# A change to a kernel

A Trainium2 kernel in Tile for eight cores. Each change is traced through the code before it is run; then its result is given, and at the end why.

## The inputs

From the reference program:

~~~python
kernel_name = 'mk_seq_preln_d2_jaxref_r4_616591'
~~~

The reference program's inputs, by name, type and shape, before any split over the cores:

~~~text
L0_attn_x: bfloat16 [4, 512, 1024]
L0_ffn_W_base: bfloat16 [1024, 1024]
L0_ffn_b_base: bfloat16 [1024]
L0_ffn_W_gate: bfloat16 [8, 1024]
L0_ffn_A: bfloat16 [8, 16, 1024]
L0_ffn_B: bfloat16 [8, 1024, 16]
L1_attn_wq_a: bfloat16 [256, 1024]
L1_attn_q_a_ln_w: bfloat16 [256]
L1_attn_wq_b: bfloat16 [4096, 256]
L1_attn_wkv_a: bfloat16 [128, 1024]
L1_attn_kv_a_ln_w: bfloat16 [64]
L1_attn_wkv_b: bfloat16 [6144, 64]
L1_attn_wo: bfloat16 [1024, 4096]
L1_ffn_W: bfloat16 [1024, 1024]
L1_ffn_b: bfloat16 [1024]
L1_ffn_A: bfloat16 [8, 16, 1024]
L1_ffn_B: bfloat16 [8, 1024, 16]
L1_ffn_router_W: bfloat16 [8, 1024]
L1_ffn_router_b: bfloat16 [8]
~~~

## The kernel

This version passes the check below.

~~~python
import contextlib
import math
import ml_dtypes
import numpy as np
import concourse.bass as bass
from concourse import mybir
from concourse.libnrt import PhysicalAddress
from concourse.replica_groups import get_dma_mask_from_physical, logical_to_physical_core_id
BF = mybir.dt.bfloat16
FH = mybir.dt.float16
F32 = mybir.dt.float32
I32 = mybir.dt.int32
ACT = mybir.ActivationFunctionType
ALU = mybir.AluOpType
AX = mybir.AxisListType
C4 = 11
GROUP = [list(range(8))]
SM_SCALE = 128 ** -0.5 * (0.1 * math.log(128.0) + 1.0) ** 2
W8 = ("core_a", "core_b", "hbm")
def input_shard_spec():
    return {
        "L0_ffn_W_base": (W8, None),
        "L0_ffn_W_gate": (None, W8),
        "L0_ffn_A": (None, None, W8),
        "L0_ffn_B": (None, W8, None),
        "L1_attn_wq_a": (None, W8),
        "L1_attn_wkv_a": (None, W8),
        "L1_attn_wq_b": (W8, None),
        "L1_attn_wkv_b": (W8, None),
        "L1_attn_wo": (None, W8),
        "L1_ffn_W": (W8, None),
        "L1_ffn_A": (None, None, W8),
        "L1_ffn_B": (None, W8, None),
        "L1_ffn_router_W": (None, W8),
    }
def _rope_tables():
    dim, base, factor = 64, 10000.0, 128.0
    def corr(r):
        return dim * math.log(2048 / (r * 2 * math.pi)) / (2 * math.log(base))
    low = max(math.floor(corr(32.0)), 0)
    high = min(math.ceil(corr(1.0)), dim - 1)
    hi = high + 0.001 if low == high else float(high)
    ramp = np.clip((np.arange(dim // 2, dtype=np.float32) - low) / (hi - low), 0.0, 1.0)
    keep = 1.0 - ramp
    extra = 1.0 / base ** (np.arange(0, dim, 2, dtype=np.float32) / dim)
    inv = extra / factor * (1.0 - keep) + extra * keep
    fr = np.outer(np.arange(512, dtype=np.float32), inv)
    emb = np.concatenate([fr, fr], -1)
    return np.cos(emb).astype(np.float32), np.sin(emb).astype(np.float32)
def _tables():
    p = np.arange(128)
    pairs = [(n, m) for n in range(4) for m in range(n, 4)]
    selg = np.zeros((128, 10, 64), np.float32)
    for k, (n, m) in enumerate(pairs):
        for lh in range(2):
            for c in {n * 4 + m, m * 4 + n}:
                selg[lh * 64:(lh + 1) * 64, k, lh * 32 + c] = 1.0
    perm = np.zeros((64, 64), np.float32)
    for j in range(32):
        perm[2 * j, j] = 1.0
        perm[2 * j + 1, j + 32] = 1.0
    rot = np.concatenate([-perm[:, 32:], perm[:, :32]], 1)
    pm = np.zeros((128, 192), np.float32)
    pm[:64, :64] = np.eye(64)
    pm[64:, 64:128] = perm
    pm[64:, 128:] = rot
    cb = np.concatenate([np.eye(128), pm, selg.reshape(128, 640)], 1).astype(ml_dtypes.bfloat16)
    m64 = np.zeros((128, 4, 16), np.float32)
    par = np.zeros((128, 128), np.float32)
    for i in range(128):
        h, q = i // 16, i % 16
        m64[i, h // 2, q] = 1.0
        par[i, (h % 2) * 64:(h % 2) * 64 + 64] = 1.0
    selr = np.zeros((128, 16), np.float32)
    selr[p, p % 16] = 1.0
    ch = np.concatenate([np.eye(128), m64.reshape(128, 64), par, selr], 1).astype(np.float16)
    pair = np.zeros((128, 128), np.float32)
    pair[p, p % 64] = 0.5
    pair[p, p % 64 + 64] = 0.5
    i2 = np.zeros((128, 2), np.float32)
    i2[:2] = np.eye(2)
    cf = np.concatenate([pair, i2], 1).astype(np.float32)
    cos, sin = _rope_tables()
    pf = np.zeros((8, 128, 386), np.float32)
    mk = np.zeros((8, 128, 128), np.float32)
    q = p % 16
    for r in range(8):
        pos = np.tile(8 * np.arange(64) + r, 2)
        pf[r, :64, 0:128] = 1.0
        pf[r, 64:, 0:128] = cos[pos].T
        pf[r, :64, 128:256] = sin[pos].T
        pf[r, 64:, 128:256] = sin[pos].T
        pf[r, :, 256:320] = cos[pos]
        pf[r, :, 320:384] = sin[pos]
        inr = ((pos >= 179) & (pos < 511)).astype(np.float32)
        for n2 in range(2):
            pf[r, n2 * 64:(n2 + 1) * 64, 384 + n2] = inr[:64]
        for rk in range(8):
            for ck in range(16):
                bad = (ck > q) | ((ck == q) & (rk > r))
                mk[r, :, rk * 16 + ck] = np.where(bad, 1e30, 0.0)
    return cb, ch, cf, pf, mk.astype(ml_dtypes.bfloat16)
def kernel(tc, ins, outs):
    nc = tc.nc
    out = outs[0]
    pid = nc.partition_id()
    cb_np, ch_np, cf_np, pf_np, mk_np = _tables()
    cb_d, ch_d, cf_d = nc.inline_tensor(cb_np, "tab_cb"), nc.inline_tensor(ch_np, "tab_ch"), nc.inline_tensor(cf_np, "tab_cf")
    pf_d, mk_d = nc.inline_tensor(pf_np, "tab_pf"), nc.inline_tensor(mk_np, "tab_mk")
    V, S, G, T = nc.vector, nc.scalar, nc.gpsimd, nc.tensor
    def bc(ap, shape):
        return ap.to_broadcast(shape)
    with tc.sbuf_pool(name="keep", bufs=1) as kp, tc.psum_pool(name="ps", bufs=2) as ps, \
            tc.sbuf_pool(name="wk", bufs=2) as wk:
        def ps_s():
            return ps.tile([128, 512], F32, name="s", tag="s", bufs=3)
        def ps_a(shape, dt):
            return ps.tile(shape, dt, name="a", tag="a")
        def ps_o(shape, dt=F32):
            return ps.tile(shape, dt, name="o", tag="o", bufs=1)
        def ps_f(shape, dt=F32):
            return ps.tile(shape, dt, name="f", tag="f", bufs=2)
        def c4(dt, cols, name):
            return wk.tile([128, cols], dt, name=name, tag="c4", bufs=C4)
        gr = kp.tile([128, 1024], FH, name="gr")
        w0 = kp.tile([128, 8, 1288], BF, name="w0")
        qa = kp.tile([128, 8, 448], BF, name="qa")
        wq = kp.tile([128, 8, 2, 768], FH, name="wq")
        wov = kp.tile([128, 8, 2, 1024], FH, name="wov")
        w1 = kp.tile([128, 8, 1288], BF, name="w1")
        kall = kp.tile([128, 2, 8, 128], FH, name="kall")
        rall = kp.tile([2, 2, 8, 8], F32, name="rall")
        e16 = kp.tile([128, 8192], BF, name="e16")
        won = e16[:, 0:4096].rearrange("p (b v) -> p b v", b=8)
        woT = e16[:, 4096:8192].rearrange("p (h d) -> p h d", h=4)
        yall = [e16[:].rearrange("p (r d) -> p r d", r=8),
                wq[:].rearrange("p r a f -> p (r a f)")[:, 0:8192].bitcast(BF).rearrange("p (r d) -> p r d", r=8)]
        kp2 = [gr[:].rearrange("p (a k) -> p a k", a=8), w0[:].rearrange("p r f -> p (r f)")[:, 4096:5120].bitcast(FH).rearrange("p (a k) -> p a k", a=8)]
        oT = w0[:].rearrange("p r f -> p (r f)")[:, 0:4096].bitcast(FH).rearrange("p (t h k) -> p t h k", t=2, h=16)
        cb = kp.tile([128, 960], BF, name="cb")
        ch = kp.tile([128, 336], FH, name="ch")
        cf = kp.tile([128, 130], F32, name="cf")
        pf = kp.tile([128, 386], F32, name="pf")
        mk = kp.tile([128, 128], BF, name="mk")
        x = kp.tile([128, 2, 1024], F32, name="x")
        idb, pmx, selg = cb[:, 0:128], cb[:, 128:320], cb[:, 320:960].rearrange("p (k c) -> p k c", k=10)
        idh, m64, par = ch[:, 0:128], ch[:, 128:192], ch[:, 192:320]
        selr, pairm, id2 = ch[:, 320:336], cf[:, 0:128], cf[0:2, 128:130]
        cosq, sinq, cosk, sink = pf[:, 0:128], pf[:, 128:256], pf[:, 256:320], pf[:, 320:384]
        def rsqrt(dst, src, eps, k):
            q_ = wk.tile([128, 4, 4], F32, name="rsq", bufs=6)
            v, y, a, z = (q_[:, j, 0:k] for j in range(4))
            V.tensor_scalar(v, src, eps, 256.0, op0=ALU.add, op1=ALU.mult)
            V.tensor_scalar(y.bitcast(I32), v.bitcast(I32), -0.5, 1597463007.0, op0=ALU.mult, op1=ALU.add)
            for src_, dst_, cst in ((y, z, 3.0), (z, dst, 12.0)):
                if k == 1:
                    V.scalar_tensor_tensor(a, v, src_, src_, op0=ALU.mult, op1=ALU.mult)
                else:
                    V.tensor_tensor(a, v, src_, op=ALU.mult)
                    V.tensor_tensor(a, a, src_, op=ALU.mult)
                V.scalar_tensor_tensor(dst_, a, cst, src_, op0=ALU.subtract, op1=ALU.mult)
        with tc.collective(replica_groups=GROUP, sems=14,
                           shared_outs=[t[:] for t in (gr, w0, qa, wq, wov, w1, kall, rall, e16)]) as cc:
            sems = list(cc.sems)
            def bcast(k, dst, src, pat):
                inc = cc.remote_dma_broadcast_einops(dst, src, remote_sem=sems[k], repeat=pat)
                cc.wait_inc(sems[k], inc, acquire=[dst])
            xA = c4(BF, 2048, "xA")[:].rearrange("p (n l) -> p n l", n=4)
            xB = c4(BF, 2048, "xB")[:].rearrange("p (t l) -> p t l", t=2)
            xv = ins["L0_attn_x"].rearrange("b (c r) l -> r c b l", r=8)[bass.ds(pid, 1)].rearrange("o c b l -> (o c) b l")
            for lh in range(2):
                (nc.sync, nc.scalar)[lh].dma_start(out=xA[lh * 64:(lh + 1) * 64], in_=xv[:, :, lh * 512:(lh + 1) * 512])
            warm = kp.tile([1, 1], F32, name="warm")
            G.memset(warm[:], 0.0)
            S.activation(warm[:], warm[:], ACT.Exp)
            nc.sync.dma_start(out=cf[:], in_=cf_d[:, :])
            nc.sync.dma_start(out=cb[:], in_=cb_d[:, :])
            nc.sync.dma_start(out=ch[:], in_=ch_d[:, :])
            n0 = c4(BF, 1664, "n0")
            n1 = c4(BF, 1536, "n1")
            n2_ = c4(BF, 2048, "n2")
            W0n, A0n, B0n, qan, kan = n0[:, 0:1024], n0[:, 1024:1152], n0[:, 1152:1280], n0[:, 1280:1536], n0[:, 1536:1664]
            W1n, A1n, B1n, gn = n1[:, 0:1024], n1[:, 1024:1152], n1[:, 1152:1280], n1[0:8, 1280:1536]
            qbn, qrhs, wvn = n2_[:, 0:1024], n2_[:, 1024:1792], n2_[:, 1792:2048]
            qan, gn = qan.rearrange("p (b d) -> p b d", b=2), gn.rearrange("p (b d) -> p b d", b=2)
            qbn, qrhs, wvn = qbn.rearrange("p (h d) -> p h d", h=4), qrhs.rearrange("p (h d) -> p h d", h=4), wvn.rearrange("p (h d) -> p h d", h=4)
            nc.sync.dma_start(out=W0n, in_=ins["L0_ffn_W_base"][:, :])
            nc.sync.dma_start(out=A0n, in_=ins["L0_ffn_A"].rearrange("e r d -> (e r) d"))
            nc.sync.dma_start(out=gn[:, 0], in_=ins["L0_ffn_W_gate"][:, :])
            nc.sync.dma_start(out=gn[:, 1], in_=ins["L1_ffn_router_W"][:, :])
            xvt = xv.rearrange("c (t n) l -> c n t l", n=2)
            for k in range(2):
                nc.sync.dma_start(out=xB[k * 64:(k + 1) * 64], in_=xvt[:, k])
            G.memset(qrhs, 0.0)
            wkvb = ins["L1_attn_wkv_b"].rearrange("(h p) d -> p h d", p=192)
            nc.sync.dma_start(out=qrhs[0:64, :, 0:64], in_=wkvb[0:64])
            nc.sync.dma_start(out=wvn, in_=wkvb[64:192])
            qw16 = kp.tile([128, 2], BF, name="qw16")
            nc.sync.dma_start(out=qw16[:], in_=ins["L1_attn_q_a_ln_w"].rearrange("(b p) -> p b", p=128))
            nc.sync.dma_start(out=won, in_=ins["L1_attn_wo"].rearrange("(b p) v -> p b v", p=128))
            bia = kp.tile([1, 2, 1024], BF, name="bia")
            nc.sync.dma_start(out=bia[:, 0], in_=ins["L0_ffn_b_base"][:].unsqueeze(0))
            nc.sync.dma_start(out=bia[:, 1], in_=ins["L1_ffn_b"][:].unsqueeze(0))
            nc.sync.dma_start(out=pf[:], in_=pf_d[bass.ds(pid, 1)].rearrange("o p f -> (o p) f"))
            nc.sync.dma_start(out=mk[:], in_=mk_d[bass.ds(pid, 1)].rearrange("o p f -> (o p) f"))
            kw16 = kp.tile([128, 64], BF, name="kw16")
            nc.sync.dma_start(out=kw16[:], in_=ins["L1_attn_kv_a_ln_w"][:].unsqueeze(0).to_broadcast([128, 64]))
            rb16 = kp.tile([2, 8], BF, name="rb16")
            nc.sync.dma_start(out=rb16[:], in_=ins["L1_ffn_router_b"][:].unsqueeze(0).to_broadcast([2, 8]))
            nc.sync.dma_start(out=W1n, in_=ins["L1_ffn_W"][:, :])
            nc.sync.dma_start(out=A1n, in_=ins["L1_ffn_A"].rearrange("e r d -> (e r) d"))
            nc.sync.dma_start(out=B1n.rearrange("p (e r) -> p e r", e=8), in_=ins["L1_ffn_B"].rearrange("e o r -> o e r"))
            rb8 = kp.tile([2, 8], F32, name="rb8")
            G.tensor_scalar(rb8[:], rb16[:], 0.125, None, op0=ALU.mult)
            win = kp.tile([128, 2], FH, name="win")
            G.tensor_copy(win[:], pf[:, 384:386])
            for h in range(4):
                G.tensor_copy(qrhs[64:128, h, 64:192], pmx[64:128, 64:192])
            ones = kp.tile([1, 128], BF, name="ones")
            G.memset(ones[:], 1.0)
            lhz = kall[:].rearrange("p t r k -> p (t r k)")[:, 0:512]
            V.memset(lhz, 0.0)
            def keep_warm(n, src):
                pz = ps_s()
                for _ in range(n):
                    T.matmul(pz[:], src[:, 0:128], src, start=True, stop=True, skip_group_check=True)
            keep_warm(12, lhz)
            ET = mybir.EngineType
            whole = contextlib.ExitStack()
            whole.enter_context(tc.manual_schedule(engines={ET.Pool}))
            early = contextlib.ExitStack()
            early.enter_context(tc.manual_schedule(engines={ET.PE}))
            st = wk.tile([128, 4, 6], F32, name="st", bufs=1)
            mv = wk.tile([128, 4, 2], F32, name="mv", bufs=1)
            me = wk.tile([128, 4, 2], F32, name="me", bufs=1)
            jk = wk.tile([128, 512], FH, name="jk", tag="pp", bufs=4)
            for n in (2, 3):
                S.activation(jk[:], xA[:, n], ACT.Identity, scale=1.0 / 512, accum_out=me[:, n, 0:1])
                S.activation(jk[:], xA[:, n], ACT.Square, scale=512.0 ** -0.5, accum_out=me[:, n, 1:2])
            nc.scalar.dma_start(out=B0n.rearrange("p (e r) -> p e r", e=8), in_=ins["L0_ffn_B"].rearrange("e o r -> o e r"))
            nc.scalar.dma_start(out=qan, in_=ins["L1_attn_wq_a"].rearrange("(b p) d -> p b d", p=128))
            nc.scalar.dma_start(out=kan, in_=ins["L1_attn_wkv_a"][:, :])
            nc.scalar.dma_start(out=qbn, in_=ins["L1_attn_wq_b"].rearrange("(h p) d -> p h d", p=128))
            for n in range(2):
                V.bn_stats(st[:, n], xA[:, n])
                V.bn_aggr(mv[:, n], st[:, n])
            V.tensor_copy(me[:, 0:2, 0], mv[:, 0:2, 0])
            V.tensor_tensor(me[:, 0:2, 1], mv[:, 0:2, 0], mv[:, 0:2, 0], op=ALU.mult)
            V.tensor_tensor(me[:, 0:2, 1], me[:, 0:2, 1], mv[:, 0:2, 1], op=ALU.add)
            pst = ps_o([128, 8])
            T.matmul(pst[:], pairm, me[:].rearrange("p n k -> p (n k)"), start=True, stop=True)
            keep_warm(7, cb[:, 320:832])
            mr = wk.tile([128, 4, 2], F32, name="mr", bufs=1)
            V.tensor_copy(mr[:], pst[:].rearrange("p (n k) -> p n k", k=2))
            m2 = wk.tile([128, 4], F32, name="m2", bufs=1)
            V.tensor_tensor(m2[:], mr[:, :, 0], mr[:, :, 0], op=ALU.mult)
            V.tensor_tensor(m2[:], mr[:, :, 1], m2[:], op=ALU.subtract)
            rsqrt(mr[:, :, 1], m2[:], 1e-5, 4)
            V.scalar_tensor_tensor(m2[:], mr[:, :, 0], -1.0, mr[:, :, 1], op0=ALU.mult, op1=ALU.mult)
            hA = c4(FH, 2048, "hA")[:].rearrange("p (n l) -> p n l", n=4)
            psg = ps_o([64, 512])
            prods = []
            for n in range(3, -1, -1):
                w = 4 - n
                if n < 2:
                    S.activation(hA[:, n], xA[:, n], ACT.Identity, scale=mr[:, n, 1:2], bias=m2[:, n:n + 1])
                else:
                    V.tensor_scalar(hA[:, n], xA[:, n], mr[:, n, 0:1], mr[:, n, 1:2], op0=ALU.subtract, op1=ALU.mult)
                prod = c4(FH, 2048, "prod")[:].rearrange("p (j l) -> p j l", j=4)
                for j0 in range(0, w, 2):
                    j1 = min(j0 + 2, w) if n == 0 else w
                    if j0 < 2 or n == 0:
                        (G if n == 3 else V).tensor_tensor(prod[:, j0:j1], bc(hA[:, n:n + 1], [128, j1 - j0, 512]), hA[:, n + j0:n + j1], op=ALU.mult)
                base = sum(4 - j for j in range(n))
                prods.append([(selg[:, base + j], prod[:, j]) for j in range(w)])
            early.close()
            early.enter_context(tc.manual_schedule(engines={ET.PE, ET.DVE, ET.Activation}))
            mms = prods[1] + prods[2] + prods[0] + prods[3]
            for k, (sel_, prod_) in enumerate(mms):
                T.matmul(psg[:], sel_, prod_, start=(k == 0), stop=(k == 9))
            gs = wk.tile([128, 1024], FH, name="gs", tag="pp", bufs=4)
            for lh in range(2):
                S.activation(gs[0:16, lh * 512:(lh + 1) * 512], psg[lh * 32:lh * 32 + 16], ACT.Copy, scale=512.0 ** -0.5)
            bcast(0, gr[:], gs[0:16, :], "R p f -> S (R p) f")
            hT = c4(FH, 2048, "hT")[:].rearrange("p (a j n c) -> p a j n c", a=2, j=4, n=4)
            for j in range(4):
                pt = ps_a([128, 4, 2, 64], FH)
                for n in range(4):
                    T.transpose(pt[:, n].rearrange("p a c -> p (a c)"), hA[:, n, j * 128:(j + 1) * 128], idh)
                S.copy(hT[:, :, j].rearrange("p a n c -> p n a c"), pt[:])
            s1 = c4(BF, 1288, "s1")
            pt = ps_a([128, 1024], BF)
            for b in range(8):
                T.transpose(pt[:, b * 128:(b + 1) * 128], W0n[:, b * 128:(b + 1) * 128], idb)
            S.copy(s1[:, 0:1024], pt[:])
            pt = ps_a([128, 1024], BF)
            T.transpose(pt[:, 0:128], B0n, idb)
            T.transpose(pt[:, 128:256], A0n, idb)
            T.transpose(pt[:, 256:264], gn[:, 0], idb[0:8, 0:8])
            T.transpose(pt[:, 264:272], gn[:, 1], idb[0:8, 0:8])
            V.tensor_copy(s1[:, 1024:1288], pt[:, 0:264])
            bcast(1, w0[:], s1[:, 0:1288], "R p f -> S p R f")
            s5 = c4(BF, 1288, "s5")
            V.tensor_copy(s5[:, 1280:1288], pt[:, 264:272])
            s2 = c4(BF, 448, "s2")
            pt = ps_a([128, 1024], BF)
            for b in range(2):
                T.transpose(pt[:, b * 128:(b + 1) * 128], qan[:, b], idb)
            S.copy(s2[:, 0:256], pt[:, 0:256])
            pk = ps_a([128, 192], F32)
            T.matmul(pk[:], kan, pmx, start=True, stop=True)
            V.tensor_copy(s2[:, 256:448], pk[:])
            bcast(2, qa[:], s2[:], "R p f -> S p R f")
            qw = kp.tile([128, 2], F32, name="qw")
            V.tensor_scalar(qw[:], qw16[:], -SM_SCALE, None, op0=ALU.mult)
            def prep_wq():
                s3 = c4(FH, 1536, "s3")[:].rearrange("p (a f) -> p a f", a=2)
                for lb in range(2):
                    pq, pr_ = ps_s(), ps_a([128, 256], F32)
                    for h in range(4):
                        lw = qbn[:, h, lb * 128:(lb + 1) * 128]
                        T.matmul(pq[:, h * 128:(h + 1) * 128], lw, qrhs[:, h, 0:128], start=True, stop=True)
                        T.matmul(pr_[:, h * 64:64 + h * 64], lw, qrhs[:, h, 128:192], start=True, stop=True)
                    S.activation(s3[:, lb, 0:512], pq[:], ACT.Copy, scale=qw[:, lb:lb + 1])
                    S.activation(s3[:, lb, 512:768], pr_[:], ACT.Copy, scale=qw[:, lb:lb + 1])
                bcast(3, wq[:], s3, "R p a f -> S p R a f")
            s4_, WT = [], {}
            def prep_wov_t(h, copy=True):
                pt = WT[h] = (ps_f if h < 2 else ps_a)([128, 1024], BF)
                for b in range(8):
                    T.transpose(pt[:, b * 128:(b + 1) * 128], won[:, b, h * 128:(h + 1) * 128], idb)
                if copy:
                    prep_wov_c(h)
            def prep_wov_c(h):
                S.copy(woT[:, h], WT[h][:])
            def prep_wov_m(pr, *halves):
                if pr == 0:
                    s4_.append(c4(FH, 2048, "s4")[:].rearrange("p (a f) -> p a f", a=2))
                for half in halves:
                    po = ps_f([128, 512])
                    for hh in range(2):
                        T.matmul(po[hh * 64:(hh + 1) * 64, :], wvn[:, pr * 2 + hh],
                                 woT[:, pr * 2 + hh, half * 512:(half + 1) * 512], start=True, stop=True)
                    S.copy(s4_[0][:, pr, half * 512:(half + 1) * 512], po[:])
            def prep_w1():
                pt = ps_a([128, 1024], BF)
                for b in range(8):
                    T.transpose(pt[:, b * 128:(b + 1) * 128], W1n[:, b * 128:(b + 1) * 128], idb)
                S.copy(s5[:, 0:1024], pt[:])
                pt = ps_a([128, 1024], BF)
                T.transpose(pt[:, 0:128], B1n, idb)
                T.transpose(pt[:, 128:256], A1n, idb)
                V.tensor_copy(s5[:, 1024:1280], pt[:, 0:256])
            pg = ps_o([128, 8, 16])
            for b in range(8):
                T.matmul(pg[:, b], gr[:, b * 128:(b + 1) * 128], selr, start=True, stop=True)
            gv = pg[:].rearrange("p b (m n) -> p b n m", m=4)
            mx = wk.tile([128, 8, 4], F32, name="mx", bufs=1)
            V.tensor_reduce(mx[:], gv, axis=AX.X, op=ALU.max)
            e = wk.tile([128, 2, 8, 16], F32, name="e", bufs=1)
            em = lambda k: e[:, k].rearrange("p b (m n) -> p b m n", m=4)
            en = lambda k: e[:, k].rearrange("p b (m n) -> p b n m", m=4)
            V.tensor_tensor(em(0), pg[:].rearrange("p b (m n) -> p b m n", m=4), bc(mx[:].unsqueeze(2), [128, 8, 4, 4]), op=ALU.subtract)
            S.activation(e[:, 0], e[:, 0], ACT.Exp)
            prep_wq()
            se = wk.tile([128, 8, 4], F32, name="se", bufs=1)
            V.tensor_reduce(se[:], en(0), axis=AX.X, op=ALU.add)
            V.reciprocal(se[:], se[:])
            V.tensor_tensor(em(1), em(0), bc(se[:].unsqueeze(2), [128, 8, 4, 4]), op=ALU.mult)
            V.tensor_scalar(e[:, 1, :, 0:16:5], e[:, 1, :, 0:16:5], 1.0, None, op0=ALU.add)
            P2 = wk.tile([128, 8, 16, 2], FH, name="P2", bufs=1)
            for d in range(2):
                V.tensor_copy(P2[:, :, :, d], e[:, 1])
            prep_wov_t(0)
            prep_wov_t(1)
            hTv = hT.rearrange("p a j n c -> p (a j) n c")
            st0 = [wk.tile([128, 2, 6], F32, name="lnst", bufs=4) for _ in range(2)]
            PM = []
            for b in range(8):
                if b % 4 == 0:
                    PM.append([ps_s() if b == 0 else ps_f([128, 512]) for t in range(2)])
                    for t in range(2):
                        T.matmul(PM[-1][t][:], idb, xB[:, t, b * 128:b * 128 + 512], start=True, stop=False, skip_group_check=True)
                bb, pm_ = b % 4, PM[b // 4]
                tmp = wk.tile([128, 1024], FH, name="tmp", tag="pp", bufs=4)
                (G if b == 3 else V).tensor_tensor(tmp[:].rearrange("p (m n c d) -> p (m n) c d", m=4, n=4, d=2).rearrange("p (m n) c d -> p m n (c d)", m=4).rearrange("p m n (c d) -> p m n c d", d=2),
                                bc(P2[:, b].rearrange("p (m n) d -> p m n d", m=4).unsqueeze(3), [128, 4, 4, 32, 2]),
                                bc(hTv[:, b].unsqueeze(2), [128, 4, 4, 64]).rearrange("p m n (c d) -> p m n c d", d=2), op=ALU.mult)
                tv = tmp[:].rearrange("p (m t k) -> p m t k", m=4, t=2)
                for t in range(2):
                    for m in range(4):
                        T.matmul(pm_[t][:, bb * 128:(bb + 1) * 128], tv[:, m, t], idh, start=False, stop=(m == 3), skip_group_check=True)
            def msg_out(t, b2):
                V.bn_stats(st0[t][:, b2], PM[b2][t][:])
                S.copy(x[:, t, b2 * 512:(b2 + 1) * 512], PM[b2][t][:])
            prep_wov_t(2, False)
            prep_wov_t(3, False)
            keep_warm(7, cb[:, 320:832])
            msg_out(0, 0)
            prep_wov_c(2)
            msg_out(0, 1)
            prep_wov_c(3)
            def norm_stats(ts, s_):
                k_ = len(ts)
                mv_ = wk.tile([128, 4, 2], F32, name="lnmv", bufs=4)
                for j, t in enumerate(ts):
                    V.bn_aggr(mv_[:, j * 2:j * 2 + 2, 0], s_[t][:])
                rsqrt(mv_[:, 0:k_, 1], mv_[:, 1:k_ * 2:2, 0], 1e-5, k_)
                V.scalar_tensor_tensor(mv_[:, 2:2 + k_, 1], mv_[:, 0:k_ * 2:2, 0], -1.0, mv_[:, 0:k_, 1], op0=ALU.mult, op1=ALU.mult)
                return [(mv_[:, j * 2:j * 2 + 1, 0], mv_[:, j:j + 1, 1], mv_[:, 2 + j:3 + j, 1]) for j in range(k_)]
            def norm_apply(t, sc):
                lt = c4(FH, 2048, "lnh")
                S.activation(lt[:, 640:1024], x[:, t, 640:1024], ACT.Identity, scale=sc[1], bias=sc[2])
                V.tensor_scalar(lt[:, 0:640], x[:, t, 0:640], sc[0], sc[1], op0=ALU.subtract, op1=ALU.mult)
                return lt
            def transpose_h(h_, hT_):
                p0, p1 = ps_a([128, 5, 128], FH), ps_a([128, 3, 128], FH)
                for b_ in range(8):
                    T.transpose(p0[:, b_] if b_ < 5 else p1[:, b_ - 5], h_[:, b_ * 128:(b_ + 1) * 128], idh)
                V.tensor_copy(hT_[:, 0:5], p0[:])
                S.copy(hT_[:, 5:8], p1[:])
            def layer_norm_b(lt):
                h_, hT_ = lt[:, 0:1024], lt[:, 1024:2048].rearrange("p (b k) -> p b k", b=8)
                transpose_h(h_, hT_)
                return hT_
            st_ = {}
            def ffn0_gate(t, h1):
                pl = ps_o([128, 136])
                for b in range(8):
                    T.matmul(pl[:], h1[:, b], w0[:, b, 1152:1288], start=(b == 0), stop=(b == 7))
                st_[t] = [pl]
            def ffn0_route(t):
                pl, = st_[t]
                lg = wk.tile([128, 4, 8], F32, name="lg", bufs=4)
                lg0, m8, ge, rw = (lg[:, j] for j in range(4))
                V.tensor_copy(lg0, pl[:, 128:136])
                V.max(m8, lg0)
                V.tensor_scalar(ge, lg0, m8[:, 1:2], None, op0=ALU.is_ge)
                V.tensor_scalar(lg0, lg0, m8[:, 0:1], None, op0=ALU.subtract)
                S.activation(lg0, lg0, ACT.Exp)
                V.tensor_tensor(rw, lg0, ge, op=ALU.mult)
                sm = wk.tile([128, 1], F32, name="sm", bufs=4)
                V.tensor_reduce(sm[:], rw, axis=AX.X, op=ALU.add)
                V.reciprocal(sm[:], sm[:])
                V.tensor_scalar(rw, rw, sm[:], None, op0=ALU.mult)
                tw = wk.tile([128, 2, 128], FH, name="tw")
                V.tensor_tensor(tw[:, 0].rearrange("p (e r) -> p e r", e=8), pl[:, 0:128].rearrange("p (e r) -> p e r", e=8),
                                bc(rw.unsqueeze(2), [128, 8, 16]), op=ALU.mult)
                st_[t] = [tw]
            F0 = {}
            def ffn0_base(t, half, b0, b1, h1):
                if b0 == 0:
                    F0[t, half] = ps_s()
                    T.matmul(F0[t, half][:], ones[:], bia[:, 0, half * 512:(half + 1) * 512], start=True, stop=False)
                for b in range(b0, b1):
                    T.matmul(F0[t, half][:], h1[:, b], w0[:, half * 4:half * 4 + 4, b * 128:(b + 1) * 128], start=False, stop=False)
            def ffn0_mix(t):
                tw, = st_[t]
                pt = ps_a([128, 128], FH)
                T.transpose(pt[:], tw[:, 0], idh)
                S.copy(tw[:, 1], pt[:])
            def ffn0_lora(t, half):
                T.matmul(F0[t, half][:], st_[t][0][:, 1], w0[:, half * 4:half * 4 + 4, 1024:1152], start=False, stop=True)
            def ffn0_out(t, half):
                hs = slice(half * 512, (half + 1) * 512)
                V.tensor_tensor(x[:, t, hs], F0[t, half][:], x[:, t, hs], op=ALU.add)
                V.bn_stats(st1[t][:, half], x[:, t, hs])
            def lat_mm(h2):
                pl = ps_f([128, 448])
                for b in range(8):
                    T.matmul(pl[:], h2[:, b], qa[:, b], start=(b == 0), stop=(b == 7))
                return pl
            def lat_a(t, pl):
                k1 = wk.tile([128, 2, 64], F32, name="k1", bufs=1)
                V.tensor_tensor(k1[:, 0], pl[:, 320:384], cosk, op=ALU.mult)
                V.tensor_tensor(k1[:, 1], pl[:, 384:448], sink, op=ALU.mult)
                ss = wk.tile([128, 4], F32, name="ss")
                sj = wk.tile([128, 256], FH, name="sj", bufs=1)
                S.activation(sj[:, 0:64], pl[:, 256:320], ACT.Square, scale=1.0 / 8, accum_out=ss[:, 0:1])
                S.activation(sj[:], pl[:, 0:256], ACT.Square, scale=1.0 / 16, accum_out=ss[:, 1:2])
                nat = wk.tile([128, 384], FH, name="nat", bufs=1)
                V.tensor_tensor(nat[:, 64:128], k1[:, 0], k1[:, 1], op=ALU.add)
                rsqrt(ss[:, 2:4], ss[:, 0:2], 1e-6, 2)
                V.scalar_tensor_tensor(nat[:, 0:64], pl[:, 256:320], ss[:, 2:3], kw16[:], op0=ALU.mult, op1=ALU.mult)
                S.activation(nat[:, 128:384], pl[:, 0:256], ACT.Copy, scale=ss[:, 3:4])
                st_[2 + t] = nat
            LK = {}
            def send_keys(t):
                bcast(6 + t, kall[:, t], LK[t][:, 0], "R p f -> S p R f")
            def lat_b(t):
                nat = st_[2 + t]
                lat = wk.tile([128, 3, 128], FH, name="lat")
                pk_, pt = ps_o([128, 128], FH), ps_a([128, 2, 128], FH)
                T.transpose(pk_[:], nat[:, 0:128], idh)
                V.tensor_copy(lat[:, 0], pk_[:])
                LK[t] = lat
                if t == 0:
                    send_keys(0)
                for j in range(2):
                    T.transpose(pt[:, j], nat[:, (j + 1) * 128:(j + 2) * 128], idh)
                S.copy(lat[:, 1:3], pt[:])
                return lat[:, 1:3]
            def queries(t, hg, ql):
                qt = c4(FH, 2048, "qt")
                q = qt[:, 0:1024].rearrange("p (a h q) -> p h a q", a=8, h=8)
                t2 = qt[:, 1024:1536]
                v = lambda ap, n: ap.rearrange("p (h a q) -> p h a q", h=n, a=8)
                b4 = lambda ap, n: bc(ap.rearrange("p (a q) -> p a q", a=8).unsqueeze(1), [128, n, 8, 16])
                hold = {}
                def main_pe(rr):
                    pq = hold[rr] = ps_f([128, 512])
                    for h in range(4):
                        for lb in range(2):
                            T.matmul(pq[:, h * 128:(h + 1) * 128], wq[:, hg * 2 + rr, lb, h * 128:(h + 1) * 128], ql[:, lb], start=(lb == 0), stop=(lb == 1))
                def main_v(rr):
                    V.tensor_tensor(q[:, rr * 4:rr * 4 + 4], v(hold[rr][:], 4), b4(cosq, 4), op=ALU.mult)
                def rot_pe():
                    pq = hold[2] = ps_f([128, 512])
                    for k in range(4):
                        for lb in range(2):
                            T.matmul(pq[:, k * 128:(k + 1) * 128], wq[:, hg * 2 + k // 2, lb, 512 + k % 2 * 128:640 + k % 2 * 128], ql[:, lb], start=(lb == 0), stop=(lb == 1))
                def rot_v():
                    V.tensor_tensor(v(t2, 4), v(hold[2][:], 4), b4(sinq, 4), op=ALU.mult)
                def add(rr):
                    for k in range(2):
                        dst = q[64:128, rr * 4 + k:rr * 4 + 4:2]
                        (G if k else V).tensor_tensor(dst, dst, v(t2[k * 64:(k + 1) * 64, rr * 256:(rr + 1) * 256], 2), op=ALU.add)
                chunks = [[lambda: rot_pe()],
                          [lambda: main_pe(0), lambda: rot_v()],
                          [lambda: main_pe(1), lambda: main_v(0), lambda: add(0)],
                          [lambda: main_v(1), lambda: add(1)]]
                return qt[:, 0:1024].rearrange("p (a k) -> p a k", a=8), chunks
            def values_zero():
                ve = c4(FH, 1536, "veo")[:].rearrange("p (a f) -> p a f", a=8)
                G.memset(ve[:, :, 0:64], 0.0)
                G.memset(ve[:, :, 128:192], 0.0)
                return ve
            def keys(t):
                V.tensor_copy(kp2[t].rearrange("p a (r c) -> p a r c", r=8), kall[:, t].rearrange("p r (a c) -> p a r c", a=8))
            def values(t, ve):
                pv_ = ps_a([128, 8, 64], FH)
                for a in range(8):
                    T.transpose(pv_[:, a], kp2[t][0:64, a], idh[0:64, 0:64])
                V.tensor_copy(ve[:, :, 64:128], pv_[:])
                return ve
            class Unit:
                pass
            blocks = [(t, hg) for t in range(2) for hg in range(4)]
            units = []
            for t, hg in blocks:
                for i in range(4):
                    for n in range(2):
                        u = Unit()
                        u.t, u.hg, u.i, u.n, u.w, u.k = t, hg, i, n, 128 * (i + 1), len(units)
                        units.append(u)
            def st_S(u):
                u.s = ps_s()
                T.matmul(u.s[:, 0:u.w], Q[u.t, u.hg][:, u.n * 4 + u.i], kp2[u.t][:, u.n * 4:u.n * 4 + u.i + 1].rearrange("p a k -> p (a k)"),
                         start=True, stop=False, skip_group_check=True)
                T.matmul(u.s[:, u.w - 128:u.w], idb, mk[:], start=False, stop=True, skip_group_check=True)
            def st_M(u):
                u.mn = wk.tile([128, 1], F32, name="mn", bufs=4)
                V.tensor_reduce(u.mn[:], u.s[:, 0:u.w], axis=AX.X, op=ALU.min)
            def st_E(u):
                if u.i == 0 and u.n == 0:
                    RS[u.t, u.hg] = wk.tile([128, 2, 4], F32, name="rs", bufs=3)
                u.pp = wk.tile([128, 2, 512], FH, name="pp", tag="pp", bufs=4)
                S.activation(u.pp[:, 0, 0:u.w], u.s[:, 0:u.w], ACT.Exp, scale=-1.0, bias=u.mn[:], accum_out=RS[u.t, u.hg][:, u.n, u.i:u.i + 1])
            def st_X(u):
                u.pt = ps_a([128, 4, 128], FH)
                for j in range(u.i + 1):
                    T.transpose(u.pt[:, j], u.pp[:, 0, j * 128:(j + 1) * 128], idh)
            def st_C(u):
                (V.tensor_copy if u.k % 4 == 3 else S.copy)(u.pp[:, 1, 0:u.w], u.pt[:, 0:u.i + 1].rearrange("p j k -> p (j k)"))
            def st_O(u):
                if u.i == 0 and u.n == 0:
                    PO[u.t, u.hg] = ps_o([128, 2, 4, 4, 16])
                po = PO[u.t, u.hg]
                pe = u.pp[:, 1].rearrange("p (j h e q) -> p j e h q", j=4, e=2, q=16)
                for j in range(u.i + 1):
                    T.matmul(po[:, u.n, u.i], VE[u.t][:, u.n * 4 + j, 64:192], pe[:, j, 0], start=(j == 0), stop=False, skip_group_check=True)
                    T.matmul(po[:, u.n, u.i], VE[u.t][:, u.n * 4 + j, 0:128], pe[:, j, 1], start=False, stop=(j == u.i), skip_group_check=True)
            def finish(t, hg, last=False):
                rs, hold = RS[t, hg], {}
                def a():
                    nb = hold["nb"] = c4(FH, 2048, "nb")
                    V.reciprocal(rs[:], rs[:])
                    G.tensor_tensor(nb[:, 0:512].rearrange("p (a k) -> p a k", a=8), bc(m64.unsqueeze(1), [128, 8, 64]),
                                    bc(rs[:].rearrange("p n i -> p (n i)").unsqueeze(2), [128, 8, 64]), op=ALU.mult)
                    S.copy(nb[:, 1024:2048].bitcast(F32), PO[t, hg][:].rearrange("p n i h q -> p (n i h q)"))
                def b():
                    pn = hold["pn"] = ps_a([128, 512], F32)
                    T.matmul(pn[:], par, hold["nb"][:, 0:512], start=True, stop=True)
                def c():
                    V.tensor_tensor(oT[:, t, hg * 4:hg * 4 + 4].rearrange("p h (a q) -> p a h q", a=8),
                                    hold["nb"][:, 1024:2048].bitcast(F32).rearrange("p (a h q) -> p a h q", a=8, h=4),
                                    hold["pn"][:].rearrange("p (a h q) -> p a h q", a=8, h=4), op=ALU.mult)
                def a_last():
                    nb = hold["nb"] = c4(FH, 2048, "nb")
                    V.reciprocal(rs[:], rs[:])
                    V.tensor_tensor(nb[:, 0:512].rearrange("p (a k) -> p a k", a=8), bc(m64.unsqueeze(1), [128, 8, 64]),
                                    bc(rs[:].rearrange("p n i -> p (n i)").unsqueeze(2), [128, 8, 64]), op=ALU.mult)
                def b_last():
                    b()
                    S.copy(hold["nb"][:, 1024:2048].bitcast(F32), hold["pn"][:])
                def c_last():
                    V.tensor_tensor(oT[:, t, hg * 4:hg * 4 + 4].rearrange("p h (a q) -> p a h q", a=8),
                                    PO[t, hg][:].rearrange("p n i h q -> p (n i) h q"),
                                    hold["nb"][:, 1024:2048].bitcast(F32).rearrange("p (a h q) -> p a h q", a=8, h=4), op=ALU.mult)
                return (a_last, b_last, c_last) if last else (a, b, c)
            PW = {}
            def project(t, p0, p1):
                for half in range(2):
                    hs = slice(half * 512, (half + 1) * 512)
                    if p0 == 0:
                        PW[t, half] = ps_f([128, 512])
                    pw = PW[t, half]
                    for g in range(p0, p1, 4):
                        for pr in range(g, g + 4):
                            T.matmul(pw[:], oT[:, t, pr], wov[:, pr // 2, pr % 2, hs], start=(pr == 0), stop=(pr == 15))
                        yield
                    if p1 == 16:
                        if half == 0:
                            PW[t, "st"] = wk.tile([128, 2, 6], F32, name="lnst", bufs=4)
                        V.tensor_tensor(x[:, t, hs], pw[:], x[:, t, hs], op=ALU.add)
                        V.bn_stats(PW[t, "st"][:, half], x[:, t, hs])
                        yield
            F = {}
            def ffn1_norm(t):
                lt = norm_apply(t, norm_stats((0,), [PW[t, "st"]])[0])
                h_, h3 = lt[:, 0:1024], lt[:, 1024:2048].rearrange("p (b k) -> p b k", b=8)
                F[t] = {"h": h_, "h3": h3}
            def ffn1_router(t, between=lambda: None):
                h_ = F[t]["h"]
                pq = ps_a([128, 8, 2], F32)
                for b in range(8):
                    T.matmul(pq[:, b], h_[:, b * 128:(b + 1) * 128], win[:], start=True, stop=True)
                qm = wk.tile([128, 8, 2], BF, name="qm", bufs=2)
                qm2 = wk.tile([128, 8, 2], BF, name="qm2", bufs=2)
                V.tensor_copy(qm[:], pq[:])
                V.tensor_tensor(qm2[:], pq[:], qm[:], op=ALU.subtract)
                between()
                keep_warm(1, cb[:, 320:832])
                pr_ = ps_a([2, 8], F32)
                for k_, q_ in enumerate((qm, qm2)):
                    for b in range(8):
                        T.matmul(pr_[:], q_[:, b], w1[:, b, 1280:1288], start=(k_ == 0 and b == 0), stop=(k_ == 1 and b == 7))
                rsd = wk.tile([2, 8], F32, name="rsd")
                V.scalar_tensor_tensor(rsd[:], pr_[:], -1.0 / 332, rb8[:], op0=ALU.mult, op1=ALU.subtract)
                F[t]["rsd"] = rsd
            def ffn1_send(t):
                bcast(8 + t, rall[:, t], F[t]["rsd"][:], "R p f -> S p R f")
            def ffn1_transpose(t):
                h_, h3 = F[t]["h"], F[t]["h3"]
                transpose_h(h_, h3)
            def ffn1_lowrank(t):
                ptt = ps_a([128, 128], F32)
                for b in range(8):
                    T.matmul(ptt[:], w1[:, b, 1152:1280], F[t]["h3"][:, b], start=(b == 0), stop=(b == 7))
                tS = F[t]["tS"] = wk.tile([128, 128], F32, name="tS", bufs=2)
                S.copy(tS[:], ptt[:])
            def ffn1_base(t, half, tile_=None, b0=0, b1=8):
                if b0 == 0:
                    F[t][half] = tile_
                    T.matmul(tile_[:], ones[:], bia[:, 1, half * 512:(half + 1) * 512], start=True, stop=False)
                o_ = F[t][half]
                for b in range(b0, b1):
                    T.matmul(o_[:], F[t]["h3"][:, b], w1[:, half * 4:half * 4 + 4, b * 128:(b + 1) * 128], start=False, stop=False)
            def ffn1_route(t):
                rl = wk.tile([2, 12], F32, name="rl")
                V.tensor_reduce(rl[:, 0:8], rall[:, t].rearrange("p r e -> p e r"), axis=AX.X, op=ALU.add)
                V.tensor_reduce(rl[:, 8:9], rl[:, 0:8], axis=AX.X, op=ALU.min)
                S.activation(rl[:, 0:8], rl[:, 0:8], ACT.Exp, scale=-1.0, bias=rl[:, 8:9], accum_out=rl[:, 9:10])
                V.reciprocal(rl[:, 9:10], rl[:, 9:10])
                rx = wk.tile([2, 8, 16], F32, name="rx")
                V.tensor_scalar(rx[:], bc(rl[:, 0:8].unsqueeze(2), [2, 8, 16]), rl[:, 9:10], 2.0, op0=ALU.mult, op1=ALU.mult)
                prw = ps_a([128, 2], F32)
                T.matmul(prw[:], rx[:].rearrange("p e r -> p (e r)"), id2, start=True, stop=True)
                tT = F[t]["tT"] = wk.tile([128, 2, 64], FH, name="tT")
                V.tensor_tensor(tT[:], F[t]["tS"][:].rearrange("p (n c) -> p n c", n=2), bc(prw[:].unsqueeze(2), [128, 2, 64]), op=ALU.mult)
            def ffn1_lora(t, half):
                T.matmul(F[t][half][:], F[t]["tT"][:].rearrange("p n c -> p (n c)"), w1[:, half * 4:half * 4 + 4, 1024:1152], start=False, stop=True)
            def ffn1_out(t, half):
                F[t]["y"] = yall[t][:, 0]
                hs = slice(half * 512, (half + 1) * 512)
                if t == 0 and half == 0:
                    yc = c4(F32, 512, "yc")[:]
                    S.copy(yc, F[t][half][:])
                    G.tensor_tensor(F[t]["y"][:, hs], yc, x[:, t, hs], op=ALU.add)
                    return
                V.tensor_tensor(F[t]["y"][:, hs], F[t][half][:], x[:, t, hs], op=ALU.add)
            ov = out.rearrange("(t n) (c r) d -> t n c r d", n=2, r=8)
            def send(k, t, y, hs):
                for arm in tc.SwitchCoreId([mybir.EngineType.Pool], n=128):
                    rank = arm.logical % 8
                    phys = [logical_to_physical_core_id(arm.logical - rank + r, arm.node_id_4) for r in range(8)]
                    masks = [get_dma_mask_from_physical(p_, phys[0]) for p_ in phys]
                    dst = PhysicalAddress.from_phys(phys[0], node_id=arm.node_id_4)
                    if rank == 0:
                        cc.wait_inc(sems[k], sum(m.bit_count() for m in masks[1:]), acquire=[yall[t][:, 1:8, hs]])
                    else:
                        cc.remote_dma(yall[t][:, rank, hs], y[:, hs], remote_sem=sems[k], pid=dst.pnc, routing_id=dst.rid, dma_engine_mask=masks[rank])
            def store(t, half):
                hs = slice(half * 512, (half + 1) * 512)
                send(10 + t * 2 + half, t, F[t]["y"], hs)
                with tc.If(pid == 0):
                    for n in range(2):
                        nc.sync.dma_start(out=ov[t, n, :, :, hs], in_=yall[t][n * 64:(n + 1) * 64, :, hs])
            early.close()
            st1 = [wk.tile([128, 2, 6], F32, name="lnst", bufs=4) for _ in range(2)]
            Q, VE, PO, RS = {}, {}, {}, {}
            ql = []
            with tc.manual_schedule(engines={ET.PE, ET.DVE, ET.Activation}):
                ha = norm_apply(0, norm_stats((0,), st0)[0])
                msg_out(1, 0)
                h1 = [layer_norm_b(ha)]
                keep_warm(1, cb[:, 320:832])
                msg_out(1, 1)
                ffn0_gate(0, h1[0])
                ffn0_route(0)
                ffn0_base(0, 0, 0, 8, h1[0])
                ffn0_mix(0)
                hb = norm_apply(1, norm_stats((1,), st0)[0])
                ffn0_base(0, 1, 0, 2, h1[0])
                ffn0_lora(0, 0)
                ffn0_out(0, 0)
                ffn0_base(0, 1, 2, 8, h1[0])
                ffn0_lora(0, 1)
                h1.append(layer_norm_b(hb))
                ffn0_out(0, 1)
                ffn0_gate(1, h1[1])
                prep_wov_m(0, 0, 1)
                prep_wov_m(1, 0)
                ha = norm_apply(0, norm_stats((0,), st1)[0])
                prep_wov_m(1, 1)
                ffn0_base(1, 0, 0, 8, h1[1])
                h2 = layer_norm_b(ha)
                pl0 = lat_mm(h2)
                ffn0_route(1)
                ffn0_base(1, 1, 0, 8, h1[1])
                lat_a(0, pl0)
                ffn0_mix(1)
                ve0 = values_zero()
                ql.append(lat_b(0))
                bcast(4, wov[:], s4_[0], "R p a f -> S p R a f")
                ffn0_lora(1, 0)
                ffn0_lora(1, 1)
                Q[0, 0], ch_ = queries(0, 0, ql[0])
                ch_[0][0]()
                ffn0_out(1, 0)
                for c_ in ch_[1:]:
                    for f in c_:
                        f()
                keys(0)
            with contextlib.nullcontext():
                work = {k: [] for k in range(-2, 80)}
                for b, (t, hg) in enumerate(blocks[1:]):
                    nxt, ch_ = None, None
                    def start(t=t, hg=hg, b=b):
                        Q[t, hg], ch2 = queries(t, hg, ql[t])
                        for j, c_ in enumerate(ch2):
                            work[b * 8 + 2 + j] += c_
                    work[b * 8 + 1].append(start)
                def second():
                    lt = norm_apply(1, norm_stats((1,), st1)[0])
                    yield
                    hT_ = layer_norm_b(lt)
                    yield
                    lat_a(1, lat_mm(hT_))
                    yield
                    yield
                    ql.append(lat_b(1))
                    for _ in range(3):
                        yield
                    send_keys(1)
                gen2 = second()
                for k in range(1, 18, 2):
                    work[k].append(lambda: next(gen2, None))
                work[-2].append(lambda: VE.__setitem__(0, values(0, ve0)))
                work[-1].append(lambda: ffn0_out(1, 1))
                work[4].append(prep_w1)
                work[12].append(lambda: bcast(5, w1[:], s5[:, 0:1288], "R p f -> S p R f"))
                work[23].append(lambda: (keys(1), VE.__setitem__(1, values(1, values_zero()))))
                def chain():
                    yield from project(0, 0, 16)
                    ffn1_norm(0)
                    yield
                    yield
                    ffn1_router(0)
                    yield
                    ffn1_transpose(0)
                    yield
                    ffn1_lowrank(0)
                    yield
                    yield
                    ffn1_send(0)
                    for _ in range(6):
                        yield
                    ffn1_route(0)
                    yield
                    while True:
                        if step[0] < 57:
                            yield
                        else:
                            break
                    yield from project(1, 0, 12)
                step = [0]
                gen = chain()
                for k in range(34, 64):
                    work[k].append(lambda: next(gen, None))
                hand = contextlib.ExitStack()
                hand.enter_context(tc.manual_schedule(engines={ET.PE, ET.DVE, ET.Activation}))
                for k in range(-2, 64):
                    if k == 2:
                        hand.close()
                        hand2 = contextlib.ExitStack()
                        hand2.enter_context(tc.manual_schedule(engines={ET.Activation}))
                    if k == 63:
                        hand2.close()
                    step[0] = k
                    if 0 <= k + 2 < 64:
                        st_S(units[k + 2])
                        st_M(units[k + 2])
                    if 0 <= k + 1 < 64:
                        st_E(units[k + 1])
                    if 0 <= k < 64:
                        st_X(units[k])
                        st_C(units[k])
                    if 0 <= k - 1 < 64:
                        st_O(units[k - 1])
                        if (k - 1) % 8 == 7:
                            a, b, c = finish(*blocks[(k - 1) // 8])
                            a()
                            work[k + 1].append(b)
                            work[k + 2].append(c)
                    for f in work.get(k, []):
                        f()
                step[0] = 64
                for _ in gen:
                    pass
                a, b, c = finish(*blocks[7], last=True)
                a()
                b()
                st_O(units[63])
            with tc.manual_schedule(engines={ET.PE, ET.DVE, ET.Activation}):
                ffn1_base(0, 0, ps_s(), 0, 3)
                c()
                for _ in project(1, 12, 16):
                    pass
                ffn1_base(0, 0, None, 3, 8)
                ffn1_lora(0, 0)
                ffn1_out(0, 0)
                store(0, 0)
                ffn1_base(0, 1, ps_s())
                ffn1_lora(0, 1)
                ffn1_norm(1)
                ffn1_router(1, lambda: ffn1_transpose(1))
                ffn1_send(1)
                ffn1_out(0, 1)
                store(0, 1)
                ffn1_base(1, 0, ps_f([128, 512]), 0, 2)
                ffn1_lowrank(1)
                ffn1_base(1, 0, None, 2, 6)
                ffn1_route(1)
                ffn1_base(1, 0, None, 6, 8)
                ffn1_base(1, 1, ps_f([128, 512]), 0, 1)
                ffn1_lora(1, 0)
                ffn1_out(1, 0)
                store(1, 0)
                ffn1_base(1, 1, None, 1, 8)
                ffn1_lora(1, 1)
                ffn1_out(1, 1)
                store(1, 1)
            whole.close()
~~~

## The check

Each version is built for the chip and then run in the instruction-level simulator with its race detector on. The run must end, and the outputs must be finite and agree with the reference within bounds. A version can fail by a data race, a semaphore race, a deadlock, NaN or inf, wrong values, a read of memory that it has not written, or a refusal by the build. The simulator fills memory that was never written with NaN and refuses most reads of bytes that still belong to an earlier tile. Tile gives a tile its slot at its first write; tiles of one tag take their slots in the order in which the code first writes them, while other ready work may be reordered; a deadlock over slots is found when the kernel is built.

## Change 1, to the kernel above

~~~diff
--- before.py
+++ after.py
@@ -814,7 +814,7 @@
                     if k == 2:
                         hand.close()
                         hand2 = contextlib.ExitStack()
-                        hand2.enter_context(tc.manual_schedule(engines={ET.Activation}))
+                        hand2.enter_context(tc.manual_schedule(engines={ET.PE, ET.Activation}))
                     if k == 63:
                         hand2.close()
                     step[0] = k
~~~

### Trace

1. The diff has one hunk. From k == 2 until k == 63 the attention loop is entered with `tc.manual_schedule(engines={ET.PE, ET.Activation})` where it was `{ET.Activation}`. No tile, shape, index or semaphore changes. From k == 2 until k == 63 is the window; what it touches is the issue order of every PE instruction traced at k = 2..62, among them scores, transposes, `st_O`, `queries`, `project`, the `second()` and `chain()` generators. The PSUM tags they write are s (bufs 3), a (2), f (2) and o (1), together 3+2+2+1 = 8 banks.

2. What manual means here. The builder's source is not printed. The kernel places `st_X`, `b()` and `keep_warm` by hand under the same context in the other phases, so the listed engine keeps code order. Pool is manual throughout (`whole`), Activation is manual already, and DVE stays free in this window. With PE in code order, a PE write that waits for a slot holds up every later PE instruction. The question for each tag is therefore whether a slot's release needs PE work that the code places after the waiting write.

3. Tag s. At trip k, `st_S(units[k + 2])` takes a slot. The three-slot ring gives the slot of unit k-1, whose last reader is `st_E(units[k-1])`, traced at trip k-2. It needs ACT and the DVE `st_M`, both earlier in code. First trip k=2 takes unit 4 against unit 1; a middle trip k=30 takes unit 32 against unit 29; at k=62 no score remains. This tag closes.

4. Tag f. In `queries`, `rot_pe` is at 8b+2, `main_pe(0)` then `rot_v` at 8b+3, and `main_pe(1)` then `main_v(0)` at 8b+4. Suppose `project(0, 0, 16)` from k=34 holds one slot. `main_pe(0)` then needs `rot_v`, listed after it, but that is on the free DVE and reads `hold[2]`, which PE has already written. The wait ends there. `project(1, 0, 12)` starts at step 57 or later, after the last query chunk at k = 6*8+5 = 53, so its two held slots meet no query tile.

5. Tag o has a single slot. `PO[t,hg]` is first written by `st_O` of the unit with i = n = 0, at trip 8b+1, and last read by `a()`'s `S.copy(nb[:, 1024:2048].bitcast(F32), PO[t, hg]...)` at trip 8b+8. Block 0: written from k=1, read at k=8. Block 1: written at k=9 (unit 8), read at k=16, after `st_O(units[15])`. Does any other tile of tag o come between? The candidate is `pk_, pt = ps_o([128, 128], FH), ...` in `lat_b`.

6. When `lat_b(1)` runs. `gen2` advances at odd k from 1. k=1 runs `norm_apply`; k=3 `layer_norm_b`; k=5 `lat_mm` and `lat_a`; k=7 passes the second bare `yield`; k=9 reaches `ql.append(lat_b(1))`. In trip 9 the work list runs after `st_O(units[k - 1])`, that is after unit 8 has already written `PO[0, 1]` into the only o slot.

7. PE code order in trip 9 is thus: `st_O(units[8])`, then `T.transpose(pk_[:], nat[:, 0:128], idh)`. That transpose is the first write of `pk_` and needs the slot of `PO[0, 1]`. The slot is freed by the ACT copy in `finish(0, 1)` at k=16, which depends on `st_O(units[9])` to `st_O(units[15])`, PE matmuls traced at k=10..16. In code order these sit behind the transpose. Transpose waits for copy, copy for matmuls, matmuls for the transpose: a cycle.

8. Why the unchanged code escapes it. With PE free, the units 9..15 matmuls may go ahead of the waiting transpose, since they write the `PO` already holding the slot. `pk_` then lands between block 1's copy and the first write of `PO[0, 2]`. Its DVE copy feeds `send_keys(1)` on Pool at k=15, and block 1's ACT copy does not need that send. Nor is the slot freed early under the change: `PO[0, 1]` is one tile whose reader is only `a()`.

9. Remaining places: tag a tiles (`pt`, `u.pt`, `pv_`) are read in the trip that writes them, by ACT or DVE, and raise nothing earlier. The change adds no new access, so no race or stale read appears.

10. Forecast: the cycle at k=9 over the single o slot is fixed by code order and holds on every schedule that keeps PE in that order. The build should find a deadlock over slots before any simulation.

Verdict before the run: it deadlocks (chance of passing: 4 in 100).

### Result

The version deadlocked.

~~~text
concourse.bass_interp.DeadlockException: Deadlock detected!
Tile o_1099 (needed by I-1101, InstMatmult from kernel.py::494) is waiting for a slot of tag 'o' (without tag= or offset=, a tile's tag is its name) of pool 'ps' (bufs=1); all of that tag's slots are held by o_1094.
If the tiles on a line above must be live at the same time, raise bufs= for their tag or give some of them another tag.
Core 0, ins I-1102, InstTensorCopy from kernel.py::495 deadlocked waiting for instruction I-1101, InstMatmult from kernel.py::494 to complete in instruction I-1102
Core 0, ins I-1103, InstMatmult from kernel.py::500 deadlocked waiting for instruction I-1101, InstMatmult from kernel.py::494 to start in instruction I-1103
Core 0, ins I-1104, InstMatmult from kernel.py::500 deadlocked waiting for instruction I-1103, InstMatmult from kernel.py::500 to start in instruction I-1104
Core 0, ins I-1105, InstTensorCopy from kernel.py::501 deadlocked waiting for instruction I-1104, InstMatmult from kernel.py::500 to complete in instruction I-1105
Core 0, ins I-1105, InstTensorCopy from kernel.py::501 deadlocked waiting for instruction I-1103, InstMatmult from kernel.py::500 to complete in instruction I-1105
Core 0, ins I-1107, InstMatmult from kernel.py::593 deadlocked waiting for instruction I-1103, InstMatmult from kernel.py::500 to start in instruction I-1107
Core 0, ins I-1107, InstMatmult from kernel.py::593 deadlocked waiting for instruction I-1104, InstMatmult from kernel.py::500 to start in instruction I-1107
Core 0, ins I-1109, InstMatmult from kernel.py::558 deadlocked waiting for instruction I-1107, InstMatmult from kernel.py::593 to start in instruction I-1109
Core 0, ins I-1110, InstMatmult from kernel.py::560 deadlocked waiting for instruction I-1109, InstMatmult from kernel.py::558 to start in instruction I-1110
Core 0, ins I-1112, InstTensorReduce from kernel.py::563 deadlocked waiting for instruction I-1109, InstMatmul
~~~

## Trying a fix

Steps 5 to 7 found this fault. The waiting tile `o_1099` is `pk_` of `lat_b(1)`, first written by I-1101 (line 494), and the holder `o_1094` is `PO[0, 1]`. I-1107 (line 593) is the matmul of `b`, queued behind. The message is cut at I-1112.

~~~diff
--- before.py
+++ after.py
@@ -491,5 +491,5 @@
                 nat = st_[2 + t]
                 lat = wk.tile([128, 3, 128], FH, name="lat")
-                pk_, pt = ps_o([128, 128], FH), ps_a([128, 2, 128], FH)
+                pk_, pt = (ps_a if t else ps_o)([128, 128], FH), ps_a([128, 2, 128], FH)
                 T.transpose(pk_[:], nat[:, 0:128], idh)
                 V.tensor_copy(lat[:, 0], pk_[:])
~~~

For t = 1 `pk_` leaves the single o slot and takes one of the two a slots. In trip 9 `u.pt` is already copied, so `pk_` and `pt` fit, and `b` takes `pn` only after both copies. From `b` to `c` the other a slot serves `st_X`. PSUM stays at 8 banks. The remaining risk is tag f at k = 35 and 36, where `project` holds one slot and PE waits for `rot_v` or `main_v(0)` on the free DVE. Chance of passing: 88 in 100.

The patched version passed the check.

The run passed, so the wait of PE over tag f does end. The patch cures the fault for the check and keeps PE in `hand2`; the patched version was not run on a chip. At t = 1 `pk_` no longer shares the bank of `PO`; it now shares tag a with `u.pt`, `pt` and `pn`. "only after both copies" is too strong: `b` stands after both in the code, but `pn` needs only one free slot. The code shows no other place to mend.

## Why change 1 failed

A first write waits while another tile holds its tag's only slot, as the message states. With PE listed, its instructions also keep code order, as the waits "to start" show. Before the change PE was unlisted in this window, so the `st_O` matmuls that the slot's release needs could go ahead of the waiting transpose.

On a chip. The build stops while the instructions are being ordered, so no program exists and nothing reaches a chip.

The trace in hindsight. The forecast of a deadlock was right. Steps 5 to 7 decided it, and they hold for blocks 0 and 1. The general rule in step 5 does not fit block 7, whose `PO` is last read by `c_last`, after the loop.

Step 2 takes the meaning of manual order from how the kernel uses it, since the builder is not printed. Its example `b()` is wrong: every call of `b` or `b_last` is traced where PE was not listed before the change. The "to start" waits among PE instructions settle that doubt, and the patched version shows that PE can keep code order in this window once `pk_` leaves tag o.

Step 3 leaves out the `pz` that `keep_warm` in `ffn1_router(0)` writes at k = 46. It also takes an s slot, so the slot of unit k-1 is not the one reused at k = 47. The accesses that free the slots taken at k = 46 and k = 47 are all earlier in code, so no cycle follows. Step 9 leaves out `pn` of tag a, which `b` writes in one trip and `c` reads in the next; the other a slot stays free for `st_X`.

To carry over. When an engine is put into code order, check for each tag whether a tile's first write on that engine is traced while all of the tag's slots are held, and ahead of work on that engine that every release needs, directly or through another engine. A tag with one slot is the simplest case.
